# A change to a kernel

A Trainium2 kernel in raw Bass. Each change is traced through the code before it is run; then its result is given, and at the end why.

## The inputs

The reference program's inputs, by name, type and shape:

~~~text
x: float32 [4096, 128]
adj: float32 [4096, 4096]
L0_gnn_kernel: float32 [128, 128]
L0_gnn_bias: float32 [128]
L0_gnn_beta: float32 [4096]
L1_gnn_H_v: float32 [128, 1]
L2_gnn_W: float32 [128, 256]
L2_gnn_b: float32 [128]
L3_gnn_Wq: float32 [128, 128]
L3_gnn_bq: float32 [128]
L3_gnn_Wk: float32 [128, 128]
L3_gnn_bk: float32 [128]
L3_gnn_Wv: float32 [128, 128]
L3_gnn_bv: float32 [128]
L3_gnn_Ws: float32 [128, 128]
L3_gnn_bs: float32 [128]
L3_gnn_Wb: float32 [384, 1]
~~~

## The kernel

This version passes the check below. Parts that the changes do not touch are left out, as marked.

~~~python
from contextlib import ExitStack
import numpy as np
import concourse.bass as bass
from concourse import mybir
F32 = mybir.dt.float32
BF16 = mybir.dt.bfloat16
F16 = mybir.dt.float16
I32 = mybir.dt.int32
ALU = mybir.AluOpType
ACT = mybir.ActivationFunctionType
AX = mybir.AxisListType
P = 128
N = 4096
T = N // P
# ... lines 15 to 18 left out
MQ = T // NQ
SEEN = 2 * (NQ - 1)
H = 4
C = P // H
NC = N // P
QC = 4
QW = QC * P
HALF = QC // 2
# ... lines 27 to 45 stand in the diff
LOW = 0.1 * NEG
SCALE = float(np.float32(1.0) / np.float32(np.sqrt(C)))
def build(nc, x, adj_rows, k0, b0, beta, hv, w2, b2, wq, bq, wkvs, bkvs, wb, out, h1_table, h2_table, kv_table,
          adj_table, mask_table):
    ctx = ExitStack()
    with ctx:
        def sb(name, shape, dt=F32):
            return ctx.enter_context(nc.sbuf_tensor(name, shape, dt))
# ... lines 54 to 60 stand in the diff
        lnw = sb("lnw", [P, 4, T])
        ident = sb("ident", [P, P])
# ... lines 63 to 66 left out
        b0_bc = sb("b0_bc", [P, P])
        b2_bc = sb("b2_bc", [P, P])
# ... lines 69 to 76 stand in the diff
        hT = sb("hT", [P, 2, P])
        aggT = sb("aggT", [P, BW])
        totals = sb("totals", [P, T + 1, 1])
        rden = sb("rden", [P, T, 1])
# ... lines 81 to 87 stand in the diff
        iota_c = iota_s[:, 0:NC, :]
        iota_r = sb("iota_r", [P, T], F16)
# ... lines 90 to 92 left out
        iota_j = sb("iota_j", [P, TB, NP])
        row0 = sb("row0", [P, T])
        seen = sb("seen", [P, 2, TB, T])
        flag = sb("flag", [P, TB, T], BF16)
# ... lines 97 to 102 stand in the diff
        slot = sb("slot", [P, TB, T], F16)
        chunk = sb("chunk", [P, TB, T], F16)
        present = sb("present", [P, TB, NC])
        more = sb("more", [P, TB, NP])
        ends4 = sb("ends4", [P, TB])
        last_end = sb("last_end", [P, 1])
        quads = sb("quads", [P, TB])
# ... lines 110 to 119 stand in the diff
        qdiag = sb("qdiag", [P, 3, P])
        quad_tile = sb("quad_tile", [P, 3 * P], I32)
# ... lines 122 to 124 left out
        adj_flat = sb("adj_flat", [P, FLAT * QC], I32)
        pairs = sb("pairs", [P, 2 * NB + 1], I32)
        ring = work[:, 0:4 * 4096].rearrange("p (q m n) -> p q m n", q=NQ, m=MQ)
        selfterm = work[:, 16384:20480].rearrange("p (t f) -> p t f", t=T)
        degp = work[:, 20480:22528].rearrange("p (q n) -> p q n", q=NQ)
        half_sum = work[:, 16384:18432].rearrange("p (m n) -> p m n", m=MQ // 2)
        quarter_sum = work[:, 18432:19456].rearrange("p (m n) -> p m n", m=MQ // 4)
# ... lines 132 to 138 stand in the diff
        ac = work[:, 0:2048].rearrange("p (b c n) -> p b c n", b=NBUF, c=QC)
        hg1 = work[:, 2048:4112].rearrange("p (b c f) -> p b c f", b=NBUF, c=QC)
        hg2 = work[:, 2048:4096].rearrange("p (b c f) -> p b c f", b=NBUF, c=QC)
        kvg = work[:, 2048:6144].rearrange("p (b c f) -> p b c f", b=NBUF, c=QC)
# ... lines 143 to 146 left out
        eT = work[:, 12800:14848].rearrange("p (c h n) -> p c h n", c=QC, h=H)
        kT = work[:, 14848:15360]
        ring2 = work[:, 4112:4112 + 4 * 4096].rearrange("p (q m n) -> p q m n", q=NQ, m=MQ)
        aggT2 = work[:, 20496:20496 + BW]
# ... lines 151 to 157 stand in the diff
        fin = work[:, 8704:12800].rearrange("p (v t f) -> p v t f", v=4, t=FT)
# ... lines 159 to 166 stand in the diff
        iotas = sem("iotas")
# ... lines 168 to 181 left out
        pads = sem("pads")
# ... lines 183 to 189 stand in the diff
        qv_done = sem("qv_done")
# ... lines 191 to 193 left out
        ac_full = {k: [sem(f"ac_full{k}_{b}") for b in range(NBUF)] for k in (1, 2, 3)}
        hg_full = {k: [sem(f"hg_full{k}_{b}") for b in range(NBUF)] for k in (1, 2, 3)}
        link_a = sem("link_a")
        link_e = {k: sem(f"link_e{k}") for k in (1, 2, 3)}
# ... lines 198 to 218 left out
        s_read = sem("s_read")
# ... lines 220 to 229 stand in the diff
        cst = sem("cst")
# ... lines 231 to 239 left out
        post_done = {k: sem(f"post_done{k}") for k in (1, 2, 3)}
# ... lines 241 to 258 left out
        link_ln = sem("link_ln")
# ... lines 260 to 265 stand in the diff
                return
            eng.wait_ge(s, value)
        def settle(eng):
            eng.nop(nofuse=True)
        def each_tile(eng, body, n=T):
# ... lines 271 to 275 left out
        def overlapped(eng, head, tail, lead=1, n=T):
# ... lines 277 to 289 left out
        def rows_stored(eng, k, t, b):
# ... lines 291 to 306 stand in the diff
                for b in range(NBUF):
                    body(Quad(i, b))
# ... lines 309 to 331 stand in the diff
            return eng.value_load(table[0:1, bass.ds(q, 1)], min_val=0, max_val=most)
        class Link:
            def __init__(self, dve, s, per, turn=0):
                self.dve, self.s, self.per, self.base, self.n = dve, s, per, per * turn, 0
            def __call__(self, ins):
                self.n += 1
                assert self.n <= self.per
                ins.then_inc(self.s, 1)
                self.dve.wait_ge(self.s, self.base + self.n)
                settle(self.dve)
            def end(self):
                assert self.n == self.per, self.n
# ... lines 344 to 347 left out
        def _(sp):
            sp.dma_start(x_sb[:, :, :], x.rearrange("(t p) f -> p t f", p=P)).then_inc(x_full, 16)
# ... lines 350 to 358 left out
            for j, (w, b) in enumerate(zip(wkvs, bkvs)):
                sp.dma_start(wkvs_sb[:, j * P:(j + 1) * P], w).then_inc(ld, 16)
                sp.dma_start(bkvs_bc[:, j * P:(j + 1) * P],
                             b.rearrange("(a f) -> a f", a=1).to_broadcast([P, P])).then_inc(ld, 16)
# ... lines 363 to 378 left out
            def store_rows(k):
# ... lines 380 to 382 left out
                with sp.Fori(0, T // TB) as i:
                    for b in range(TB):
                        sp.wait_ge(ready, TB * i + b + 1)
                        rows = table[0:N, :].rearrange("(p m) f -> p m f", p=P)[:, bass.ds(TB * i + b, 1), :]
                        got = h_sb[:, TB * i + b, :] if k == 2 else row[:, b, :]
                        sp.dma_start(rows.rearrange("p m f -> p (m f)"), got).then_inc(row_stored[b], 16)
            def adj_read(eng, k, q):
                if k == 3:
                    eng.wait_ge(s_read, H * q + 1)
                else:
                    s, n = {1: (lgT_ready, 1), 2: (pv_done[2], 2)}[k]
# ... lines 394 to 399 stand in the diff
                        t = quad_value(sp, quad_tile, q, T)
                        sp.dma_start(mk[:, b, :], mask_table[bass.ds(q * P, P), :]).then_inc(ac_full[k][b], 16)
                        sp.dma_start(qs[:, b, :], qT[:, bass.ds(t * P, P)]).then_inc(ac_full[k][b], 16)
                        return
                    sp.dma_start(ac[:, b, :, :], adj_table[bass.ds(q * P + P, P), :]
                                 .rearrange("p (c n) -> p c n", c=QC)).then_inc(ac_full[k][b], 16)
                def store_mask(g):
                    sp.wait_ge(mk_ready, g.q + 3)
                    settle(sp)
                    sp.dma_start(mask_table[bass.ds(g.q * P, P), :], mk[:, g.b, :]).then_inc(mk_stored[g.b], 16)
                def mask_stored(g):
                    sp.wait_ge(mk_stored[g.b], 16 * (g.turn + 1))
                    settle(sp)
# ... lines 413 to 424 stand in the diff
                    sp.wait_ge(mk_ready, end.q + 3)
                    for n in range(NBUF - 1):
# ... lines 427 to 434 stand in the diff
            last = sp.value_load(pairs[0:1, 2 * NB:2 * NB + 1], min_val=1, max_val=QUADS // 2)
            for n in range(BEHIND):
                sp.dma_start(adj_table[bass.ds(last * (2 * P) + (n + 3) * P, P), :].rearrange("p (c n) -> p c n", c=QC),
                             zeros[:, :].rearrange("p (a n) -> p a n", a=1).to_broadcast([P, QC, P])).then_inc(pads, 16)
# ... lines 439 to 443 left out
            sp.wait_ge(link_e[1], 1)
            for b in range(NBUF - 1):
                sp.wait_ge(hg_full[1][b], 16 * QC * (Quad(0, b).turn + 1))
# ... lines 447 to 451 left out
            sp.wait_ge(post_done[3], T + 1)
# ... lines 453 to 459 stand in the diff
        @block.gpsimd
        def _(pool):
            for s in primed:
                pool.sem_inc(s, 1)
            nc.gpsimd.iota(iota_s[:, :, :], [[1, P], [0, T]], 0, 0, True).then_inc(iotas, 1)
            nc.gpsimd.iota(iota_r[:, :], [[1, T]], -N // 2, T, True).then_inc(iotas, 1)
            nc.gpsimd.iota(iota_n[:, :], [[P, NC]], 0, 1, True).then_inc(iotas, 1)
            nc.gpsimd.iota(iota_j[:, :, :], [[0, TB], [QW, NP]], 0, 0, True).then_inc(iotas, 1)
# ... lines 468 to 477 stand in the diff
            nc.gpsimd.memset(ident[:, :], 0.0).then_inc(cst, 1)
# ... lines 479 to 484 left out
            nc.gpsimd.memset(node_flat[:, :], N).then_inc(padded, 1)
            nc.gpsimd.memset(adj_flat[:, :], ZERO_ROW).then_inc(padded, 1)
            nc.gpsimd.memset(ag[:, :, :, :], 0.0).then_inc(padded, 1)
            pool.wait_ge(padded, 3)
            def store_half(i, h):
                pool.dma_start(adj_table[bass.ds((2 * i + h // 2) * P + P, P), h % 2 * HALF * P:(h % 2 + 1) * HALF * P]
                               .rearrange("p (c n) -> p c n", c=HALF), ag[:, h, :, :]).then_inc(ag_stored[h], 16)
            for h in range(3):
                spare = (QUADS + BEHIND + 3 + h // 2) * P
                pool.dma_start(adj_table[spare:spare + P, h % 2 * HALF * P:(h % 2 + 1) * HALF * P]
                               .rearrange("p (c n) -> p c n", c=HALF), ag[:, h, :, :]).then_inc(ag_stored[h], 16)
            for n in range(2):
# ... lines 497 to 512 stand in the diff
            def gather_pair(i):
# ... lines 514 to 522 left out
            with pool.Fori(0, 2 * NB) as n:
# ... lines 524 to 526 left out
                end = pool.value_load(pairs[0:1, bass.ds(n + 1, 1)], min_val=1, max_val=QUADS // 2)
# ... lines 528 to 533 left out
            for h in range(3):
                pool.wait_ge(ag_stored[h], 16 * last + 32)
                settle(pool)
            pool.wait_ge(ag_stored[3], 16 * last + 32)
            settle(pool)
            pool.sem_inc(ag_all, 1)
# ... lines 540 to 595 stand in the diff
                act.wait_ge(var_ready, k + 1)
                nc.scalar.activation(lnw[:, 3, :], lnw[:, 2, :], ACT.Sqrt).then_inc(std_ready, 1)
                act.wait_ge(ln_ready, k + 1)
                def relu(t, b):
                    if k in (2, 3):
                        wait(act, tr_done, T * (k - 2) + t - 3)
                    if k == 1:
                        wait(act, mean_done, t - 3)
                        rows_stored(act, k, t, b)
                    to = h_sb[:, t, :] if k == 0 else h_t[:, b, 0:P]
                    nc.scalar.activation(to, x_sb[:, t, :], ACT.Relu, bias=nmean[:, bass.ds(t, 1)],
                                         scale=rstd[:, bass.ds(t, 1)]).then_inc(ht_ready[k], 1)
                def features(t, b):
                    act.wait_ge(tr_done, T * (k - 2) + t + 1)
                    wait(act, proj_done, T * (k - 2) + t - 1)
                    nc.scalar.activation(hT[:, b % 2, :], ps[:, b % 2, 0:P], ACT.Copy).then_inc(hT_ready, 1)
# ... lines 612 to 632 left out
            def see(nb, b):
                act.wait_ge(flag_ready, nb + 1)
                for q in range(NQ - 1):
                    act.wait_ge(slot_full[q], 16 * nb + 16)
                    for half in range(2):
                        act.wait_ge(slot_seen, SEEN * nb + 2 * q + half + 1)
                        settle(act)
                        for m in range(MQ // 2 * half, MQ // 2 * (half + 1)):
                            for t in range(TB):
                                ins = nc.scalar.activation(unread[:, m % (MQ // 2) * TB + t, :],
                                                           ring[:, q, m, t * P:(t + 1) * P], ACT.Abs,
                                                           accum_out=seen[:, b, t, q * MQ + m:q * MQ + m + 1])
# ... lines 645 to 647 left out
                for t in range(TB):
                    ins = nc.scalar.activation(hbeta[:, t, :], h_sb[:, nb * TB + t, :], ACT.Copy,
                                               scale=beta_sb[:, bass.ds(nb * TB + t, 1)])
# ... lines 651 to 656 left out
            def exps1(g):
# ... lines 658 to 662 left out
                nc.scalar.activation(e1[:, b % 2, :], ps[:, b % 2, :], ACT.Exp, bias=nbest[:, b:b + 1],
                                     accum_out=part[:, b:b + 1]).then_inc(e_ready[1], 1)
            def mask1(g):
                act.wait_ge(mk_free, g.q + 1)
                nc.scalar.activation(mk[:, g.b, :], ps[:, g.b % 2, :], ACT.Relu, bias=half_neg[:, 0:1],
                                     scale=-1.0).then_inc(mk_ready, 1)
# ... lines 669 to 703 left out
            def exps3(g, heads):
                q, b = g.q, g.b
                act.wait_ge(mx_ready[3], q + 2)
                wait(act, pv_read[3], q)
                for h in heads:
                    nc.scalar.activation(e[:, b % 2, h, :], e[:, b % 2, h, :], ACT.Exp, bias=nbest3[:, b, h:h + 1],
                                         scale=SCALE, accum_out=part3[:, b, h:h + 1]).then_inc(e_ready[3], 1)
            def turned3(g, c):
                act.wait_ge(eT_done[3], QC * g.q + c + 2)
                act.wait_ge(pv_done[3], g.q + 2)
                nc.scalar.activation(eT[:, c, :, :], ps[:, 5, :].rearrange("p (h n) -> p h n", h=H),
                                     ACT.Copy).then_inc(eT_out[3], 1)
            def outputs3(g):
                act.wait_ge(pv_done[3], g.q + 3)
                act.wait_ge(o_done, g.q + 1)
                nc.scalar.activation(outT[:, :], ps[:, 7, 0:P], ACT.Copy).then_inc(oT_out, 1)
# ... lines 720 to 729 left out
            keys(Quad(0, 1))
            exps3(Quad(0, 0), range(H))
            rescale(Quad(0, 0))
            turned3(Quad(0, 0), 0)
# ... lines 734 to 754 stand in the diff
            def row_stats(k, nb):
                for j in range(TB):
                    ins = nc.vector.bn_stats(stats[:, TB * nb + j, :], x_sb[:, TB * nb + j, :])
# ... lines 758 to 777 left out
            def node_terms(k):
                def score(t, b):
                    dve.wait_ge(ht_ready[1], t + 1)
                    wait(dve, post_done[1], t)
                    nc.vector.tensor_tensor_reduce(out=junk, in0=h_t[:, b, 0:P], in1=hv_bc[:, :], scale=1.0,
                                                   scalar=0.0, op0=ALU.mult, op1=ALU.add,
                                                   accum_out=h_t[:, b, P:P + 1]).then_inc(post_done[1], 1)
                def products(t, b):
                    dve.wait_ge(proj_done, T * (k - 2) + t + 1)
                    bank = 2 + b % 2
                    if k == 3:
                        rows_stored(dve, k, t, b)
                    if k == 2:
                        nc.vector.tensor_copy(h_sb[:, t, :], ps[:, bank, P:2 * P])
# ... lines 792 to 798 stand in the diff
                return seen[:, bass.ds(nb % 2, 1), :, :].rearrange("p a t m -> p (a t) m")
# ... lines 800 to 846 left out
            def lists(nb, j):
                n = nb * TB + j
                link = Link(dve, link_l, 1, n)
                begin = dve.value_load(bounds[0:1, bass.ds(n, 1)], min_val=0, max_val=QUADS - NP)
# ... lines 851 to 861 left out
            def number_quads():
# ... lines 863 to 865 left out
                tile, begin = (qval[:, n, :] for n in range(2))
# ... lines 867 to 873 left out
                for n, (v, table) in enumerate(((tile, quad_tile), (first, quad_first))):
                    if n:
                        dve.wait_ge(qv_done, n)
                    for c in range(3):
                        ins = nc.vector.tensor_scalar(qdiag[:, c, :], ident[:, :], v[:, c:c + 1], None, ALU.mult)
                    ins.then_inc(qv_ready, 1)
                    dve.wait_ge(qv_done, n + 1)
# ... lines 881 to 887 stand in the diff
                link.end()
                nc.vector.tensor_copy(stepsi[:, :], steps[:, :]).then_inc(tables_ready, 1)
                dve.wait_ge(tables_ready, 1)
            def reduce_slot(nb, q):
                dve.wait_ge(slot_full[q], 16 * nb + 16 if not isinstance(nb, int) else 16 * (nb + 1))
# ... lines 893 to 941 left out
                row_stats(0, nb)
# ... lines 943 to 949 stand in the diff
            halves = qdiag[:, 0, 0:2 * NC]
            link(nc.vector.tensor_tensor(halves, ident[:, 0:2 * NC], ident[:, 2 * NC:4 * NC], ALU.add))
            nc.vector.tensor_tensor(sel[:, :], halves[:, 0:NC], halves[:, NC:2 * NC], ALU.add)
            link(nc.vector.tensor_scalar(row0[:, :], row0[:, :], 0.5 * N * TB, 1.0 / TB, ALU.add, ALU.mult))
# ... lines 954 to 1037 left out
            nc.vector.tensor_scalar(hmean, ps[:, 6, 0:P], 1.0 / N, None, ALU.mult).then_inc(post_done[1], 1)
            dve.wait_ge(post_done[1], T + 1)
            nc.vector.memset(sm[:, 3:3 + NBUF], 0.0)
            nc.vector.memset(totals[:, :, :], 1.0)
            nc.vector.tensor_copy(acc, hmean.rearrange("p (a f) -> p a f", a=1)
                                  .to_broadcast([P, T + 1, P])).then_inc(state_reset[1], 1)
# ... lines 1044 to 1047 left out
            end = Quad(each_quad(dve, step1), 0)
            dve.wait_ge(e_ready[1], end.q + 3)
# ... lines 1050 to 1053 left out
            node_terms(2)
# ... lines 1055 to 1065 stand in the diff
            def add_block(nb):
                rows = acc[:, TB * nb:TB * nb + TB, :]
# ... lines 1068 to 1076 left out
            dve.wait_ge(dense_read, DB)
            with dve.Fori(0, T // FT) as i:
                link = Link(dve, link_e[2], 1, i)
                tiles = bass.ds(FT * i, FT)
# ... lines 1081 to 1086 left out
            dve.wait_ge(stat_done2, T // FT + 1)
# ... lines 1088 to 1092 left out
            def scores(g):
# ... lines 1094 to 1098 left out
                for h in range(H):
                    dve.wait_ge(s_done, H * q + h + 2)
                    settle(dve)
                    nc.vector.tensor_tensor_reduce(out=e[:, b % 2, h, :], in0=ps[:, 1 + h, :], in1=mk[:, b, :], scale=1.0,
                                                   scalar=capped3[:, b, h:h + 1], op0=ALU.subtract, op1=ALU.max,
                                                   accum_out=best3[:, b, h:h + 1]).then_inc(s_read, 1)
            def maxima3(g):
# ... lines 1106 to 1109 left out
                nc.vector.tensor_scalar(nbest3[:, b, :], best3[:, b, :], -SCALE, None, ALU.mult).then_inc(mx_ready[3], 1)
                nc.vector.tensor_scalar(capped3[:, (b + 1) % NBUF, :], best3[:, b, :], cap[:, bass.ds(q + 1, 1)], None,
                                        ALU.min).then_inc(cap_ready, 1)
            def turned3(g, c):
                dve.wait_ge(eT_done[3], QC * g.q + c + 2)
# ... lines 1115 to 1134 left out
            def finish3():
                link = Link(dve, link_e[3], FIN_LINKS)
                def out_of(i):
                    return fin[:, i, :, :]
                def zeds(i):
# ... lines 1140 to 1168 stand in the diff
                scores(g.ahead(2))
# ... lines 1170 to 1184 stand in the diff
            turned3(Quad(0, 0), 1)
            end = Quad(each_quad(dve, step3), 0)
            dve.wait_ge(e_ready[3], H * end.q + H + 3)
            settle(dve)
            finish3()
        @block.tensor
# ... lines 1191 to 1197 stand in the diff
                    pe.wait_ge(ht_ready[1], t + 1)
                    mm(ps[:, 6, 0:P], ones[:, :], h_t[:, b, 0:P], start=isinstance(t, int) and t == 0,
                       stop=False).then_inc(mean_done, 1)
                def turn(t, b):
                    pe.wait_ge(ht_ready[k], t + 1)
                    wait(pe, hT_ready, T * (k - 2) + t - 1)
                    nc.tensor.transpose(ps[:, b % 2, 0:P], h_t[:, b, 0:P], ident[:, :]).then_inc(tr_done, 1)
                def multiply(t, b):
                    pe.wait_ge(hT_ready, T * (k - 2) + t + 1)
                    wait(pe, post_done[k], t - 1)
                    rows, bank = hT[:, b % 2, :], 2 + b % 2
                    if k == 2:
# ... lines 1210 to 1216 stand in the diff
                    each_tile(pe, add_rows)
                else:
                    overlapped(pe, turn, multiply)
            def places(nb):
# ... lines 1221 to 1224 left out
                mm(ps[:, 5, 256:384], ones_b[:, :], flags, start=True, stop=True).then_inc(place_done, 1)
# ... lines 1226 to 1234 left out
            def fold(nb, j):
                pe.wait_ge(list_out, nb * TB + j + 1)
                mm(ps[:, 7 if j % 2 else 3, P:P + NC], quarters[:, j % 2, :], sel[:, :], start=True, stop=True).then_inc(fold_done, 1)
# ... lines 1238 to 1360 left out
            def scores(g):
# ... lines 1362 to 1365 left out
                for h in range(H):
                    rows = slice(C * h, C * h + C)
# ... lines 1368 to 1430 left out
~~~

## The check

Each version is built for the chip and then run in the instruction-level simulator with its race detector on. The run must end, and the outputs must be finite and agree with the reference within bounds. A version can fail by a data race, a semaphore race, a deadlock, NaN or inf, wrong values, a read of memory that it has not written, or a refusal by the build. The simulator fills memory that was never written with NaN and refuses most reads of bytes that still belong to an earlier tile. The race detector takes semaphore waits and drains, with what follows from them, as order. Queue order serves between TensorE's matmuls and transposes, except in the row-tile case below; on another engine it does not order a compute instruction's write after an earlier compute instruction's read, whatever the distance. It also counts as data races, when nothing orders them, two engines on one PSUM bank and 32-partition quadrant, reads included; two matmuls from different row tiles of one tiling mode into one bank and quadrant; and two Pool instructions in which different Q7 cores both read or both write the same 16 partitions, the cores being counted from each operand's start partition. A wait on an engine's compute instruction covers its earlier compute instructions. Most reads of SBUF or PSUM bytes last written under another tensor's name are refused, padding included.

## Change 1, to the kernel above

~~~diff
--- before.py
+++ after.py
@@ -27,19 +27,20 @@
 NP = N // QW
 QUADS = T * NP
 NBUF = 4
+NBUF2 = 4
 STEPS = -(-QUADS // NBUF)
 BEHIND = 2 * (NBUF - 1)
 FLAT = QUADS + 2 * NBUF
 ZERO_ROW = NB * P * T * TB
 DB = 3
 DT = DB * TB
-FIXED = (T - DT) // NBUF - 1
+FIXED = (T - DT) // NBUF2 - 1
 EARLY = 2 * MQ
-EACH = (DB * T - EARLY) // (FIXED * NBUF)
-MOST2 = (T - DT) * NP // NBUF
+EACH = (DB * T - EARLY) // (FIXED * NBUF2)
+MOST2 = (T - DT) * NP // NBUF2
 FT = 8
 GROUPS = T // FT
-FIN_LINKS = 1 + 7 * GROUPS
+FIN_LINKS = 1 + 4 * GROUPS
 EPS = 1e-5
 NEG = -1e30
 HIGH = 1e30
@@ -54,7 +55,8 @@
         def sem(name):
             return ctx.enter_context(nc.semaphore(name))
         x_sb = sb("x_sb", [P, T, P])
-        h_sb = sb("h_sb", [P, T, P])
+        h_wide = sb("h_wide", [P, T, P + 1])
+        h_sb = h_wide[:, :, 0:P]
         stats = sb("stats", [P, T, 6])
         rstd = sb("rstd", [P, T])
         nmean = sb("nmean", [P, T])
@@ -69,8 +71,8 @@
         beta_sb = sb("beta_sb", [P, T])
         wq_sb = sb("wq_sb", [P, P])
         bq_sb = sb("bq_sb", [P, 1])
-        wkvs_sb = sb("wkvs_sb", [P, 3 * P])
-        bkvs_bc = sb("bkvs_bc", [P, 3 * P])
+        wkvs_sb = sb("wkvs_sb", [P, 3 * P + 1])
+        bkvs_bc = sb("bkvs_bc", [P, 3 * P + 1])
         wb_bc = sb("wb_bc", [P, 3 * P])
         hv_bc = sb("hv_bc", [P, P])
         h_t = sb("h_t", [P, TB, P + 1])
@@ -81,7 +83,7 @@
         unread = sb("unread", [P, MQ // 2 * TB, P], BF16)
         tiny = sb("tiny", [P, 1])
         half_neg = sb("half_neg", [P, 1])
-        work = sb("work", [P, 31240])
+        work = sb("work", [P, 30592])
         tri = sb("tri", [P, P], BF16)
         ones_b = sb("ones_b", [P, P], BF16)
         iota_s = sb("iota_s", [P, P, T], F16)
@@ -97,6 +99,7 @@
         pos = sb("pos", [P, TB, T])
         run = sb("run", [P, TB, T])
         stage = sb("stage", [P, NBUF, QC], I32)
+        adj_stage = sb("adj_stage", [P, 2, QC], I32)
         node_flat = sb("node_flat", [P, FLAT * QC], I32)
         posi = sb("posi", [P, TB, T], I32)
         sloti = sb("sloti", [P, TB, T], I32)
@@ -110,10 +113,11 @@
         ends = sb("ends", [P, T + 1])
         bounds = sb("bounds", [P, T + 1], I32)
         step_at = sb("step_at", [P, STEPS])
+        step_at2 = sb("step_at2", [P, MOST2])
         steps = sb("steps", [P, 2])
         stepsi = sb("stepsi", [P, 2], I32)
         sparse = sb("sparse", [P, 1])
-        below = sb("below", [P, STEPS])
+        below = sb("below", [P, MOST2])
         qnum = sb("qnum", [P, 3])
         qcmp = sb("qcmp", [P, 3, T])
         qval = sb("qval", [P, 3, 3])
@@ -132,7 +136,7 @@
         hbeta = work[:, 19456:19968].rearrange("p (t f) -> p t f", t=TB)
         upd = work[:, 22528:23040].rearrange("p (t f) -> p t f", t=TB)
         inv = work[:, 23040:23044]
-        ag = work[:, 30216:31240].rearrange("p (h c n) -> p h c n", h=4, c=HALF)
+        ag = work[:, 29568:30592].rearrange("p (h c n) -> p h c n", h=4, c=HALF)
         onehot = work[:, 23048:27144].bitcast(F16).rearrange("p (b s m) -> p b s m", b=2, s=P)
         coded = work[:, 27144:29192].bitcast(F16).rearrange("p (b v c m) -> p b v c m", b=2, v=2, c=NC)
         quarters = work[:, 29192:29448].rearrange("p (b s) -> p b s", b=2)
@@ -151,7 +155,8 @@
         outT, hmean, sm = (work[:, 15360 + P * n:15360 + P * n + P] for n in range(3))
         qs = work[:, 16384:16896].rearrange("p (b n) -> p b n", b=NBUF)
         mk = work[:, 16896:17920].bitcast(BF16).rearrange("p (b n) -> p b n", b=NBUF)
-        junk = work[:, 24704:24832]
+        junks = work[:, 24704:24960].rearrange("p (n f) -> p n f", n=2)
+        junk = junks[:, 0, :]
         kvrow = work[:, 6656:7680].rearrange("p (b f) -> p b f", b=TB)
         acc = work[:, 25344:29568].rearrange("p (t f) -> p t f", t=T + 1)
         acc3 = work[:, 25344:29700].rearrange("p (t h c) -> p t h c", t=T + 1, h=H)
@@ -159,8 +164,8 @@
         qT = work[:, 20480:24704]
         xr = h_sb
         rden3 = work[:, 29700:29700 + H * T].rearrange("p (t h) -> p t h", h=H)
-        zed3, xz = (work[:, 29956 + T * n:29956 + T * (n + 1)] for n in range(2))
-        xw = work[:, 18432:20480].rearrange("p (b t f) -> p b t f", b=2, t=FT)
+        zed3 = work[:, 29956:29956 + T]
+        xz = h_wide[:, :, P:P + 1]
         prodw = work[:, 6656:7680].rearrange("p (t f) -> p t f", t=FT)
         ps = ctx.enter_context(nc.psum_tensor("ps", [P, 8, 512], F32))
         ld = sem("ld")
@@ -183,7 +188,9 @@
         ag_all = sem("ag_all")
         padded = sem("padded")
         bounds_ready = sem("bounds_ready")
-        staged = {k: sem(f"staged{k}") for k in range(4)}
+        adj_staged = sem("adj_staged")
+        first_staged = sem("first_staged")
+        staged2 = sem("staged2")
         ag_full = [sem(f"ag_full{h}") for h in range(4)]
         ag_stored = [sem(f"ag_stored{h}") for h in range(4)]
         qv_ready = sem("qv_ready")
@@ -220,10 +227,9 @@
         oT_out = sem("oT_out")
         o_done = sem("o_done")
         wb_ready = sem("wb_ready")
-        xw_ready = sem("xw_ready")
-        xz_ready = sem("xz_ready")
-        xs_ready = sem("xs_ready")
-        dif_ready = sem("dif_ready")
+        gate_ready = sem("gate_ready")
+        scaled = sem("scaled")
+        fin_ready = sem("fin_ready")
         z_ready = sem("z_ready")
         ez_ready = sem("ez_ready")
         fin_out = sem("fin_out")
@@ -260,6 +266,8 @@
         link_up = sem("link_up")
         link_m = sem("link_m")
         link_u = sem("link_u")
+        link_w = sem("link_w")
+        xs_ready = sem("xs_ready")
         NLD = 15
         def wait(eng, s, value):
             if isinstance(value, int) and value <= 0:
@@ -291,16 +299,12 @@
             wait(eng, row_stored[b], 4 * T * (k - 1) + 4 * (t - b))
         def wide_row(v):
             return v.rearrange("p (a f) -> p a f", a=1).to_broadcast([P, FT, P])
-        def turned_out(i):
-            return 2 if i == 0 else 7 * i - 2
-        def blended(i):
-            return 11 + 7 * i if i < GROUPS - 1 else FIN_LINKS
         class Quad:
-            def __init__(self, turn, b):
-                self.turn, self.b, self.q = turn + b // NBUF, b % NBUF, NBUF * turn + b
+            def __init__(self, turn, b, bufs=NBUF):
+                self.turn, self.b, self.q, self.bufs = turn + b // bufs, b % bufs, bufs * turn + b, bufs
             def ahead(self, n):
-                turn = self.turn + (self.b + n) // NBUF if (self.b + n) // NBUF else self.turn
-                return Quad(turn, (self.b + n) % NBUF)
+                turn = self.turn + (self.b + n) // self.bufs if (self.b + n) // self.bufs else self.turn
+                return Quad(turn, (self.b + n) % self.bufs, self.bufs)
         def each_quad(eng, body):
             last = eng.value_load(stepsi[0:1, 0:1], min_val=1, max_val=STEPS)
             with eng.Fori(0, last) as i:
@@ -309,23 +313,26 @@
             return last
         def sparse_quads(eng, body, beside=None, between=None):
             for turn in range(FIXED):
-                for b in range(NBUF):
-                    body(Quad(turn, b))
+                for b in range(NBUF2):
+                    body(Quad(turn, b, NBUF2))
                     if beside:
-                        beside(turn * NBUF + b)
+                        beside(turn * NBUF2 + b)
             if between:
                 between()
             last = eng.value_load(stepsi[0:1, 1:2], min_val=FIXED + 1, max_val=MOST2)
             with eng.Fori(FIXED, last) as i:
-                for b in range(NBUF):
-                    body(Quad(i, b))
+                for b in range(NBUF2):
+                    body(Quad(i, b, NBUF2))
             return last
         def first_sparse(eng):
             return eng.value_load(bounds[0:1, DT:DT + 1], min_val=DT, max_val=DT * NP)
         def quad_of_unit(u):
             return -(-(u + 1 - EARLY) // EACH) - 1
+        BUFS = {1: NBUF, 2: NBUF2, 3: NBUF}
         def adj_loaded(eng, k, g):
-            eng.wait_ge(ac_full[k][g.b], (32 if k == 3 else 16) * (g.turn + 1))
+            parts = {1: 2, 2: 1, 3: 3}[k]
+            copied = 16 if k != 2 and g.b < NBUF - 1 else 0
+            eng.wait_ge(ac_full[k][g.b], 16 * parts * (g.turn + 1) - copied)
         def nodes_gathered(eng, k, g):
             eng.wait_ge(hg_full[k][g.b], 16 * QC * (g.turn + 1))
         def quad_value(eng, table, q, most):
@@ -394,6 +401,9 @@
                     eng.wait_ge(s, q + n)
             def load_adj(k):
                 begin = first_sparse(sp) if k == 2 else 0
+                bufs = BUFS[k]
+                def load_index(g):
+                    sp.dma_start(stage[:, g.b, :], node_flat[:, bass.ds(QC * g.q, QC)]).then_inc(ac_full[k][g.b], 16)
                 def load(g):
                     q, b = g.q + begin, g.b
                     if k == 3:
@@ -413,12 +423,14 @@
                     sp.sem_inc(mk_free, 1)
                 def step(g):
                     adj_read(sp, k, g.q)
-                    load(g.ahead(NBUF - 1))
+                    if k != 2:
+                        load_index(g.ahead(bufs - 1))
+                    load(g.ahead(bufs - 1))
                     if k == 1:
                         store_mask(g)
                         mask_stored(g)
-                for b in range(NBUF - 1):
-                    load(Quad(0, b))
+                for b in range(bufs - 1):
+                    load(Quad(0, b, bufs))
                 steps = sparse_quads(sp, step) if k == 2 else each_quad(sp, step)
                 if k == 1:
                     end = Quad(steps, 0)
@@ -427,8 +439,8 @@
                         sp.dma_start(mask_table[bass.ds((end.q + n) * P, P), :], mk[:, 0, :]).then_inc(mk_all, 16)
                     sp.wait_ge(mk_all, 16 * (NBUF - 1))
                     settle(sp)
-                for b in range(NBUF - 1):
-                    adj_loaded(sp, k, Quad(steps, b))
+                for b in range(bufs - 1):
+                    adj_loaded(sp, k, Quad(steps, b, bufs))
                     settle(sp)
             sp.wait_ge(list_read, T + 2)
             settle(sp)
@@ -453,7 +465,7 @@
             sp.wait_ge(q_out, T)
             load_adj(3)
             for i in range(GROUPS):
-                sp.wait_ge(link_e[3], blended(i))
+                sp.wait_ge(fin_ready, i + 1)
                 sp.dma_start(out[FT * P * i:FT * P * (i + 1), :].rearrange("(t p) f -> p t f", p=P),
                              x_sb[:, FT * i:FT * i + FT, :]).then_inc(fin_out, 16)
             sp.wait_ge(fin_out, 16 * GROUPS)
@@ -468,10 +480,11 @@
             nc.gpsimd.iota(row0[:, :], [[P * T * TB, NB], [1, TB]], -ZERO_ROW, 0, True).then_inc(iotas, 1)
             nc.gpsimd.iota(qnum[:, :], [[P, 3]], 0, 1, True).then_inc(iotas, 1)
             nc.gpsimd.iota(step_at[:, :], [[NBUF, STEPS]], 0, 0, True).then_inc(iotas, 1)
+            nc.gpsimd.iota(step_at2[:, :], [[NBUF2, MOST2]], 0, 0, True).then_inc(iotas, 1)
             nc.gpsimd.memset(ones_b[:, :], 1.0).then_inc(iotas, 1)
             nc.gpsimd.memset(tri[:, :], 1.0).then_inc(iotas, 1)
             nc.gpsimd.memset(gate[:, :, :], 1.0).then_inc(iotas, 1)
-            pool.wait_ge(iotas, 10)
+            pool.wait_ge(iotas, 11)
             nc.gpsimd.memset(gate[:, :, 0:1], 0.0).then_inc(iotas, 1)
             nc.gpsimd.affine_select(out=tri[:, :], in_=tri[:, :], compare_op=ALU.is_gt, fill=0.0,
                                     base=0, pattern=[[1, P]], channel_multiplier=-1).then_inc(iotas, 1)
@@ -497,16 +510,16 @@
                 pool.dma_start(adj_table[(QUADS + BEHIND + 2) * P:(QUADS + BEHIND + 3) * P, n * HALF * P:(n + 1) * HALF * P]
                                .rearrange("p (c n) -> p c n", c=HALF), ag[:, 3, :, :]).then_inc(ag_full[3], 16)
             def place_quad(i, n):
-                nc.gpsimd.tensor_copy(stage[:, n, :], adj_flat[:, bass.ds(2 * QC * i + QC * n, QC)]).then_inc(staged[0], 1)
+                nc.gpsimd.tensor_copy(adj_stage[:, n, :], adj_flat[:, bass.ds(2 * QC * i + QC * n, QC)]).then_inc(adj_staged, 1)
             def gather_half(i, h):
-                pool.wait_ge(staged[0], 2 * i + h // 2 + 1)
+                pool.wait_ge(adj_staged, 2 * i + h // 2 + 1)
                 pool.wait_ge(ag_stored[h], 16 * i + 16)
                 settle(pool)
                 for c in range(HALF):
                     at = h % 2 * HALF + c
                     nc.gpsimd.indirect_dma_start(
                         out=ag[:, h, c, :], out_offset=None, in_=adj_rows,
-                        in_offset=bass.IndirectOffsetOnAxis(ap=stage[:, h // 2, at:at + 1], axis=0)).then_inc(ag_full[h], 16)
+                        in_offset=bass.IndirectOffsetOnAxis(ap=adj_stage[:, h // 2, at:at + 1], axis=0)).then_inc(ag_full[h], 16)
             def half_gathered(i, h):
                 pool.wait_ge(ag_full[h], 32 * i + 32)
                 settle(pool)
@@ -540,56 +553,46 @@
             def gather_nodes(k):
                 rows, table = {1: (hg1, h1_table), 2: (hg2, h2_table), 3: (kvg, kv_table)}[k]
                 begin = first_sparse(pool) if k == 2 else 0
+                bufs = BUFS[k]
                 def place_index(g):
-                    nc.gpsimd.tensor_copy(stage[:, g.b, :], node_flat[:, bass.ds(QC * (g.q + begin), QC)]).then_inc(staged[k], 1)
-                def gather(g):
-                    q, b = g.q, g.b
-                    pool.wait_ge(staged[k], q + 1)
+                    nc.gpsimd.tensor_copy(stage[:, g.b, :], node_flat[:, bass.ds(QC * (g.q + begin), QC)]).then_inc(
+                        staged2 if k == 2 else first_staged, 1)
+                def gather(g, loaded=True):
+                    b = g.b
+                    if k == 2:
+                        pool.wait_ge(staged2, g.q + 1)
+                    elif loaded:
+                        adj_loaded(pool, k, g)
+                    else:
+                        pool.wait_ge(first_staged, (bufs - 1) * (k // 2) + b + 1)
                     settle(pool)
                     for c in range(QC):
                         nc.gpsimd.indirect_dma_start(
                             out=rows[:, b, c, :], out_offset=None, in_=table,
                             in_offset=bass.IndirectOffsetOnAxis(ap=stage[:, b, c:c + 1], axis=0)).then_inc(hg_full[k][b], 16)
                 def step(g):
-                    nodes_gathered(pool, k, g)
-                    settle(pool)
-                    place_index(g.ahead(NBUF))
                     pool.wait_ge(pv_done[k], g.q + 2)
-                    settle(pool)
-                    gather(g.ahead(NBUF - 1))
-                for b in range(NBUF):
-                    place_index(Quad(0, b))
+                    gather(g.ahead(bufs - 1))
+                for b in range(bufs if k == 2 else bufs - 1):
+                    place_index(Quad(0, b, bufs))
                 pool.wait_ge(tables_ready, 1)
                 for b in range(TB):
                     pool.wait_ge(row_stored[b], 4 * T * k)
-                for b in range(NBUF - 1):
-                    gather(Quad(0, b))
+                for b in range(bufs - 1):
+                    gather(Quad(0, b, bufs), False)
                 steps = sparse_quads(pool, step) if k == 2 else each_quad(pool, step)
-                for b in range(NBUF - 1):
-                    nodes_gathered(pool, k, Quad(steps, b))
+                for b in range(bufs - 1):
+                    nodes_gathered(pool, k, Quad(steps, b, bufs))
                     settle(pool)
-                pool.wait_ge(staged[k], Quad(steps, NBUF).q)
-                settle(pool)
+                if k == 2:
+                    pool.wait_ge(staged2, bufs * steps + bufs)
+                    settle(pool)
             pool.wait_ge(pads, 16 * (5 + BEHIND))
             gather_nodes(1)
             gather_nodes(2)
             pool.wait_ge(link_e[2], T // FT)
             nc.gpsimd.memset(acc3, 0.0).then_inc(state_reset[3], 1)
             gather_nodes(3)
-            pool.wait_ge(wb_ready, 1)
-            pool.wait_ge(post_done[3], T)
-            for i in range(GROUPS):
-                rows = xr[:, FT * i:FT * i + FT, :]
-                wait(pool, xz_ready, i - 1)
-                nc.gpsimd.tensor_tensor(xw[:, i % 2, :, :], rows, wide_row(wb_bc[:, P:2 * P]), ALU.mult).then_inc(xw_ready, 1)
-            for i in range(GROUPS):
-                rows = slice(FT * i, FT * i + FT)
-                nc.gpsimd.tensor_tensor(x_sb[:, rows, :], x_sb[:, rows, :], xr[:, rows, :], ALU.add).then_inc(xs_ready, 1)
-            pool.wait_ge(xs_ready, GROUPS)
-            for i in range(GROUPS):
-                rows = slice(FT * i, FT * i + FT)
-                pool.wait_ge(link_e[3], turned_out(i))
-                nc.gpsimd.tensor_tensor(xr[:, rows, :], fin[:, i, :, :], xr[:, rows, :], ALU.subtract).then_inc(dif_ready, 1)
         @block.scalar
         def _(act):
             def normalise(k):
@@ -734,21 +737,20 @@
             keys(Quad(0, 2))
             exps3(Quad(0, 1), (0,))
             each_quad(act, step3)
-            def row_sums(i):
-                act.wait_ge(xw_ready, i + 1)
-                for j in range(FT):
-                    ins = nc.scalar.activation(xw[:, i % 2, j, :], xw[:, i % 2, j, :], ACT.Copy,
-                                               accum_out=xz[:, FT * i + j:FT * i + j + 1])
-                ins.then_inc(xz_ready, 1)
             def exps_of(i):
                 zeds = zed3[:, FT * i:FT * i + FT]
                 act.wait_ge(z_ready, i + 1)
                 nc.scalar.activation(zeds, zeds, ACT.Exp).then_inc(ez_ready, 1)
-            row_sums(0)
-            for i in range(1, GROUPS):
-                row_sums(i)
-                exps_of(i - 1)
-            exps_of(GROUPS - 1)
+            def scale(i):
+                act.wait_ge(gate_ready, i + 1)
+                for j in range(FT):
+                    ins = nc.scalar.activation(fin[:, i, j, :], fin[:, i, j, :], ACT.Copy,
+                                               scale=zed3[:, FT * i + j:FT * i + j + 1])
+                ins.then_inc(scaled, 1)
+            for i in range(GROUPS):
+                exps_of(i)
+                if i < GROUPS - 1:
+                    scale(i)
         @block.vector
         def _(dve):
             dve.wait_ge(x_full, 16)
@@ -792,7 +794,8 @@
                         ins = nc.vector.tensor_tensor(acc[:, t, :], ps[:, bank, 0:P], b2_bc[:, :], ALU.add)
                     else:
                         nc.vector.tensor_tensor(kvrow[:, b, :], ps[:, bank, 0:2 * P], bkvs_bc[:, 0:2 * P], ALU.add)
-                        ins = nc.vector.tensor_tensor(xr[:, t, :], ps[:, bank, 2 * P:3 * P], bkvs_bc[:, 2 * P:3 * P], ALU.add)
+                        ins = nc.vector.tensor_tensor(h_wide[:, t, :], ps[:, bank, 2 * P:3 * P + 1],
+                                                      bkvs_bc[:, 2 * P:3 * P + 1], ALU.add)
                     ins.then_inc(post_done[k], 1)
                 each_tile(dve, score if k == 1 else products)
             def seen_of(nb):
@@ -881,7 +884,7 @@
                     link(nc.vector.tensor_copy(table[:, :], ps[:, 1, 0:3 * P]))
                 link(nc.vector.tensor_scalar(cap[:, :], quad_first[:, :], LOW - HIGH, HIGH, ALU.mult, ALU.add))
                 link(nc.vector.tensor_tensor(sparse[:, :], ends[:, T:T + 1], ends[:, DT:DT + 1], ALU.subtract))
-                nc.vector.tensor_scalar(below[:, :], step_at[:, :], sparse[:, 0:1], None, ALU.is_lt)
+                nc.vector.tensor_scalar(below[:, :], step_at2[:, :], sparse[:, 0:1], None, ALU.is_lt)
                 link(nc.vector.tensor_scalar(step_at[:, :], step_at[:, :], ends[:, T:T + 1], None, ALU.is_lt))
                 nc.vector.tensor_reduce(steps[:, 0:1], step_at[:, :], AX.X, ALU.add)
                 link(nc.vector.tensor_reduce(steps[:, 1:2], below[:, :], AX.X, ALU.add))
@@ -943,7 +946,7 @@
             moments(0, NB)
             dve.wait_ge(ld, 16 * NLD)
             dve.wait_ge(cst, 5)
-            dve.wait_ge(iotas, 12)
+            dve.wait_ge(iotas, 13)
             dve.wait_ge(ht_ready[0], T)
             dve.wait_ge(padded, 3)
             link = Link(dve, link_s, 2)
@@ -1055,11 +1058,24 @@
             def step2(g):
                 q, b = g.q, g.b
                 t = quad_value(dve, quad_tile, q + begin2, T)
+                ahead = g.ahead(NBUF2)
+                nodes_gathered(dve, 2, g)
+                settle(dve)
+                nc.vector.tensor_copy(stage[:, b, :], node_flat[:, bass.ds(QC * (ahead.q + begin2), QC)]).then_inc(staged2, 1)
                 dve.wait_ge(pv_done[2], q + 3)
                 settle(dve)
                 nc.vector.tensor_tensor(acc[:, t, :], acc[:, t, :], ps[:, b, 0:P], ALU.add).then_inc(pv_read[2], 1)
                 dve.wait_ge(pv_read[2], q + 3)
                 settle(dve)
+            link = Link(dve, link_w, 1)
+            nc.vector.tensor_tensor(wb_bc[:, 0:P], wb_bc[:, 0:P], wb_bc[:, 2 * P:3 * P], ALU.add)
+            link(nc.vector.tensor_tensor(wb_bc[:, P:2 * P], wb_bc[:, P:2 * P], wb_bc[:, 2 * P:3 * P], ALU.subtract))
+            link.end()
+            for n, rows in enumerate((wkvs_sb, bkvs_bc)):
+                ins = nc.vector.tensor_tensor_reduce(out=junks[:, n, :], in0=rows[:, 2 * P:3 * P], in1=wb_bc[:, P:2 * P], scale=1.0,
+                                                     scalar=0.0, op0=ALU.mult, op1=ALU.add,
+                                                     accum_out=rows[:, 3 * P:3 * P + 1])
+            ins.then_inc(wb_ready, 1)
             nc.vector.memset(acc[:, T:T + 1, :], 0.0).then_inc(state_reset[2], 1)
             dve.wait_ge(state_reset[2], 2)
             begin2 = first_sparse(dve)
@@ -1140,29 +1156,40 @@
                     return zed3[:, FT * i:FT * i + FT]
                 def outputs(i):
                     tiles = slice(FT * i, FT * i + FT)
+                    sums = zeds(i).rearrange("p (t a) -> p t a", a=1)
                     link(nc.vector.tensor_tensor(out_of(i).rearrange("p t (c h) -> p t h c", h=H),
                                                  acc3[:, tiles, :, 0:C],
                                                  rden3[:, tiles, :].rearrange("p t (h a) -> p t h a", a=1)
                                                  .to_broadcast([P, FT, H, C]), ALU.mult))
                     link(nc.vector.tensor_tensor(prodw, out_of(i), wide_row(wb_bc[:, 0:P]), ALU.mult))
+                    if i:
+                        gate_of(i - 1)
                     link(nc.vector.tensor_reduce(zeds(i), prodw, AX.X, ALU.add))
-                    dve.wait_ge(xz_ready, i + 1)
-                    nc.vector.tensor_tensor(zeds(i), zeds(i), xz[:, FT * i:FT * i + FT], ALU.add).then_inc(z_ready, 1)
+                    nc.vector.tensor_tensor(sums, sums, xz[:, tiles, :], ALU.add).then_inc(z_ready, 1)
+                    nc.vector.tensor_tensor(out_of(i), out_of(i), xr[:, tiles, :], ALU.subtract)
+                def gate_of(i):
+                    dve.wait_ge(ez_ready, i + 1)
+                    link(nc.vector.tensor_scalar(zeds(i), zeds(i), 1.0, None, ALU.add))
+                    nc.vector.reciprocal(zeds(i), zeds(i)).then_inc(gate_ready, 1)
                 def blend(i):
                     tiles = slice(FT * i, FT * i + FT)
-                    dve.wait_ge(ez_ready, i + 1)
-                    link(nc.vector.tensor_scalar(zeds(i), zeds(i), 1.0, None, ALU.add))
-                    link(nc.vector.reciprocal(zeds(i), zeds(i)))
-                    dve.wait_ge(dif_ready, i + 1)
-                    link(nc.vector.tensor_tensor(out_of(i), xr[:, tiles, :], zeds(i).rearrange("p (t a) -> p t a", a=1)
-                                                 .to_broadcast([P, FT, P]), ALU.mult))
-                    link(nc.vector.tensor_tensor(x_sb[:, tiles, :], out_of(i), x_sb[:, tiles, :], ALU.add))
+                    dve.wait_ge(scaled, i + 1)
+                    nc.vector.tensor_tensor(x_sb[:, tiles, :], out_of(i), x_sb[:, tiles, :], ALU.add).then_inc(fin_ready, 1)
+                def blend_tiles(i):
+                    dve.wait_ge(gate_ready, i + 1)
+                    for j in range(FT):
+                        t = FT * i + j
+                        ins = nc.vector.scalar_tensor_tensor(x_sb[:, t, :], fin[:, i, j, :], zed3[:, t:t + 1], x_sb[:, t, :],
+                                                             ALU.mult, ALU.add)
+                    ins.then_inc(fin_ready, 1)
                 link(nc.vector.reciprocal(rden3, acc3[:, 0:T, :, C:C + 1].rearrange("p t h a -> p t (h a)")))
+                dve.wait_ge(xs_ready, GROUPS)
                 outputs(0)
                 for i in range(1, GROUPS):
                     outputs(i)
                     blend(i - 1)
-                blend(GROUPS - 1)
+                gate_of(GROUPS - 1)
+                blend_tiles(GROUPS - 1)
                 link.end()
             def step3(g):
                 turned3(g, 3)
@@ -1170,15 +1197,16 @@
                 maxima3(g.ahead(2))
                 turned3(g.ahead(1), 1)
                 add_up3(g)
-            nc.vector.tensor_tensor(wb_bc[:, 0:P], wb_bc[:, 0:P], wb_bc[:, 2 * P:3 * P], ALU.add)
-            nc.vector.tensor_tensor(wb_bc[:, P:2 * P], wb_bc[:, P:2 * P], wb_bc[:, 2 * P:3 * P],
-                                    ALU.subtract).then_inc(wb_ready, 1)
             nc.vector.memset(sm[:, NBUF * H:2 * NBUF * H], 0.0)
             dve.wait_ge(state_reset[3], 2)
             nc.vector.memset(acc3[:, :, :, C:C + 1], 1.0).then_inc(state_reset[3], 1)
             dve.wait_ge(state_reset[3], 3)
             nc.vector.tensor_scalar(capped3[:, 0, :], best3[:, NBUF - 1, :], cap[:, 0:1], None, ALU.min).then_inc(cap_ready, 1)
             nc.vector.memset(qT[:, T * P:(T + 1) * P], 0.0).then_inc(post_done[3], 1)
+            dve.wait_ge(post_done[3], T)
+            for i in range(GROUPS):
+                tiles = slice(FT * i, FT * i + FT)
+                nc.vector.tensor_tensor(x_sb[:, tiles, :], x_sb[:, tiles, :], xr[:, tiles, :], ALU.add).then_inc(xs_ready, 1)
             for b in range(2):
                 scores(Quad(0, b))
                 maxima3(Quad(0, b))
@@ -1191,7 +1219,7 @@
         def _(pe):
             mm = nc.tensor.matmul
             pe.wait_ge(cst, 5)
-            pe.wait_ge(iotas, 12)
+            pe.wait_ge(iotas, 13)
             pe.wait_ge(ld, 16 * NLD)
             def project(k):
                 def add_rows(t, b):
@@ -1210,7 +1238,8 @@
                         ins = mm(ps[:, bank, 0:2 * P], rows, w2_sb[:, :, :].rearrange("p a o -> p (a o)"), start=True, stop=True)
                     else:
                         wait(pe, q_out, t - 1)
-                        mm(ps[:, bank, 0:3 * P], rows, wkvs_sb[:, :], start=True, stop=True)
+                        pe.wait_ge(wb_ready, 1)
+                        mm(ps[:, bank, 0:3 * P + 1], rows, wkvs_sb[:, :], start=True, stop=True)
                         ins = mm(ps[:, bank + 2, 0:P], wq_sb[:, :], rows, start=True, stop=True)
                     ins.then_inc(proj_done, 1)
                 if k == 1:
~~~

### Trace

1. Hunks in order.
 - Constants: `NBUF2 = 4`, `FIN_LINKS = 1 + 4 * GROUPS`, `MOST2` by `NBUF2`.
 - Memory: `h_wide` [P,T,129], with `h_sb` a view of it; `wkvs_sb` and `bkvs_bc` one column wider; `work` 31240→30592; `adj_stage`, `step_at2`, a resized `below`; `ag` moved to 29568:30592; `junks` two wide; `xz` in `h_wide`; `xw` gone.
 - Semaphores: `adj_staged`, `first_staged`, `staged2`, `gate_ready`, `scaled`, `fin_ready`, `link_w`.
 - `Quad` carries `bufs`; `adj_loaded` counts differently.
 - SP loads `stage` rows by DMA for k=1 and 3.
 - Pool: one more iota; node gathering reworked; final arithmetic removed.
 - ACT: `row_sums` replaced by `scale`.
 - DVE: gate column products, index copies in `step2`, an earlier residual add, a new finish.
 - PE: 385-column projection, `iotas` 13.

2. Constants. `NBUF2` equals `NBUF`, so FIXED, EACH and MOST2 keep their values. T=32, NP=8, DT=12 give MOST2 = 20*8/4 = 40. `below` and `step_at2` are both [P,40]; sparse quads number at most 160, so 40 starts of 4 suffice. Ten `iotas` increments became eleven, plus gate and tri gives 13, as DVE and PE now wait. Closed.

3. Memory. `acc` ends at 29568, exactly where `ag` starts; `quarters` ends at 29448. `ag` now overlaps `acc3`'s tail, `rden3` and `zed3`. Pool waits for every `ag_stored` before `ag_all` and before gathering nodes, and only then writes `acc3`; DVE writes `rden3` and `zed3` at the finish. All are views of the one tensor `work`. `junks` covers 24704:24960, between `qT` (ends 24704) and `acc` (25344). The views on left-out lines cannot be checked.

4. `ac_full` counts. k=1, buffer 0: the prologue `load` gives 16, each later turn 32 (index and adjacency). At turn 0 the wait is 32-16=16; at turn 2 it is 96-16=80=16+2*32. Buffer 3 has index copies from its first turn: 32*(turn+1). k=3: the prologue gives 32, later turns 48; 48*(turn+1)-16 fits, and buffer 3 gets 48 at turn 0. k=2 keeps 16 per turn. Every wait demands the total of that buffer's DMAs through its turn. Counts agree.

5. Can SP's `load_index` overwrite a row that a gather still reads? At step q it writes buffer (q+3)%4, that of quad q-1. `adj_read` precedes it: `lgT_ready` for k=1, `s_read` for k=3. That same wait frees `ac` or `mk` and `qs` of quad q-1, whose logits need its gathered rows. The lines that order the logits behind the gather are left out, but logits cannot precede the gather they consume. At k=3 step 0, `s_read` may be met by priming, so stage[3] could be written early; SP has already waited `post_done[3]` at T+1, which DVE emits after every `step2` and its `nodes_gathered`. Closed for k=3's start.

6. From k=1 to k=2, `place_index` writes stage[3]. Pool no longer waits on `nodes_gathered` inside its step, and afterwards waits only for buffers 0 to 2. With S steps, quad 4S-1 used buffer 3. Pool's last wait is `pv_done[1]` at 4S+1, which by the q+3 reader convention covers quad 4S-2. DVE's end wait `e_ready[1]` at `end.q + 3` shows logits running at least one quad ahead, so PE would have met quad 4S-1's gather before pv of 4S-2, and a wait on a PE instruction covers earlier ones. The PE order itself is left out. It probably closes, with a small residue. From k=2 to k=3, `staged2` at 4L+4 covers DVE's `nodes_gathered` of every quad.

7. `staged2` mixes incrementers. Pool makes four copies (values 1..4); DVE adds one per quad, so gather(q+3) waits q+4 and meets DVE's copy of quad q-1. DVE's copy follows `nodes_gathered(dve, 2, g)`, so the row is no longer read. Could DVE's first increment stand in for Pool's second, third or fourth? It follows the completion of quad 0's four gathers, which Pool issues after all four copies in its queue, behind the `tables_ready` and `row_stored` waits. There is no explicit wait on the later copies: gather(0) waits only for 1. If the detector did not count Pool's queue toward that, waits of 2 to 4 would be ambiguous. The final wait, `bufs * steps + bufs` = 4+4L, equals 4 plus one per quad. This stays a possible fault, not a certain one.

8. Gate column. `link_w` is called once, on the second `wb_bc` operation, and its wait covers both. The two reductions write `wkvs_sb[:,384]` and `bkvs_bc[:,384]` before `wb_ready`; PE waits on it before the k=3 matmul. 385 fp32 columns fit a 512-column bank. DVE adds bias into `h_wide[:, t, :]`, so `xz` is the residual dotted with `wb_bc[:, P:2P]`, which the removed row sums computed. All DMA inputs are behind DVE's `ld` wait.

9. Early `x_sb += xr`. `dve.wait_ge(post_done[3], T)` covers the products. ACT's reads of `x_sb` in `relu` reach DVE through `ht_ready`, PE, `proj_done`. `xs_ready` is waited on before the finish.

10. Finish, GROUPS=4. Links: one reciprocal, three per `outputs`, one per `gate_of`: 1+12+4=17=FIN_LINKS. Order: outputs(0) gives z_ready 1; ACT exps_of(0); outputs(1) holds gate_of(0), gate_ready 1; ACT scale(0), whose `fin` subtraction came earlier on DVE; exps_of(1) on z_ready 2; blend(0) on scaled 1. Last: exps_of(3) follows scale(2), which needs gate_ready 3 from outputs(3); gate_of(3) then `blend_tiles(3)` on its own gate_ready 4. No cycle. The value is x+xr+(out-xr)/(1+exp z), as before. SP stores on `fin_ready`. DVE inputs are all SBUF, from partition 0.

11. Forecast: no certain fault emerges. The riskiest access is the shared `stage` and its `staged2`: DVE's `nodes_gathered` before the copy closes the data side, and Pool's queue of copies ahead of the first gather is what must close the semaphore side. The version is more likely to pass than not, with a semaphore race as the chief alternative.

Verdict before the run: it passes the check (chance of passing: 64 in 100).

### Result

The version failed with a semaphore race.

~~~text
SemaphoreRace: DVE (I-5033) increments semaphore 122:staged2 from 4 to 5 and is not ordered after Pool (I-1747)'s wait for it >= 2, which can be met by Pool (I-1700) (incremented it to 2) and also by this update: on hardware the wait may pass after either.
~~~

## Trying a fix

Step 7 found this. I-1747 is the Pool wait for `staged2` >= 2 before `gather` of quad 1; DVE's update 4 to 5 follows quad 0's gather, which had waited only for 1. The prologue must collect all four Pool copies before releasing quad 0; its wait for 3 shares the slip.

~~~diff
--- before.py
+++ after.py
@@ -561,5 +561,5 @@
                     b = g.b
                     if k == 2:
-                        pool.wait_ge(staged2, g.q + 1)
+                        pool.wait_ge(staged2, g.q + 1 if loaded else bufs)
                     elif loaded:
                         adj_loaded(pool, k, g)
~~~

Quad 0's gather now follows a wait for all four copies, so DVE's increment to 5 follows every increment that the prologue waits and the first step's wait for 4 count. No count changes: later waits remain q + 4 and the last remains 4L + 4. The four copies precede the wait in Pool's queue, so no deadlock arises. The remaining risk is a fault later in the third pass or the new finish. Chance of passing: 80 in 100.

The patched version passed the check.

The pass confirms that waiting for four before quad 0's gather cures the race, though the patched version was not run on a chip. The first step's wait for 4, left out of the cause, is covered too. "The prologue must collect all four Pool copies" is too strong: raising `first_staged` for them and renumbering the waits is another mend. The patch gives up starting the first gather before the later copies finish.

## Why change 1 failed

Where every increment is 1, an increment that a `>=` wait does not count must be ordered after the wait, or after the increments it does count; the race detector sets that rule. Before the change Pool alone raised each `staged[k]`, so no second engine could meet these waits. Harm on a chip is unclear: the copies come first in Pool's queue, but the Trainium skill's GPSIMD page says that Pool order is no barrier between cores.

The trace in hindsight. Step 7 found the exact place but left it only a possible fault, because of what "Pool issues after all four copies in its queue". Issuing a gather behind the copies does not show that they have completed, and the check lists semaphore waits and drains as order, with queue order only between TensorE instructions. The wait for 1 covers the first copy alone. The step also weighed the increments against each other and did not place DVE's against the wait for 2, which stands after the first gather.

Step 11 repeated the error by saying that the queue of copies "must close the semaphore side", and ranked the race as the alternative. The recounts in steps 4 and 10 (`ac_full`, 17 links) hold. Step 6 left a small residue open, which the passing run did not report.

To carry over. When a change gives a semaphore a second incrementing engine, check for each wait on it that every increment which the wait does not count is ordered after that wait or after the increments meant to meet it; a wait for the first count alone does not cover the later ones.
